# A change to a kernel

A Trainium2 kernel in Tile. Each change is traced through the code before it is run; then its result is given, and at the end why.

## The inputs

From the reference program:

~~~python
kernel_name = 'mk_gnn_preln_d1_gnn_r8_954763'
_drawn_inputs = setup_inputs
def setup_inputs(seed: int=0):
    np.random.seed(seed)
    _w = jnp.asarray
    def _rec_inputs():
        import jax
        import jax.numpy as jnp
        _gk = jax.random.key(seed)
        x = -0.000202 + 1 * jax.random.normal(jax.random.fold_in(_gk, 1), (12500, 128), jnp.float32)
        src = jax.random.randint(jax.random.fold_in(_gk, 2), (400000,), 0, 12500, jnp.int32)
        dst = jax.random.randint(jax.random.fold_in(_gk, 3), (400000,), 0, 12500, jnp.int32)
        _o = jnp.argsort(dst, stable=True)
        src = src[_o]
        dst = dst[_o]
        return (x, src, dst)
    x, src, dst = _rec_inputs()
    def _L0_gnn_setup():
        import jax, jax.numpy as jnp
        import numpy as np
        N_NODES = 6250
        N_EDGES = 100000
        DIM = 128
        BN_EPS = 1e-05
        key = jax.random.key(seed)
        ks = jax.random.split(key, 12)
        d = DIM
        s = 1.0 / np.sqrt(d)
        x = jax.random.normal(ks[0], (N_NODES, d), dtype=jnp.float32)
        edge_index = jax.random.randint(ks[1], (2, N_EDGES), 0, N_NODES, dtype=jnp.int64)
        W_msg = jax.random.uniform(ks[2], (d, d), jnp.float32, -s, s)
        b_msg = jax.random.uniform(ks[3], (d,), jnp.float32, -s, s)
        sa = 1.0 / np.sqrt(2 * d)
        W_att = jax.random.uniform(ks[4], (2 * d, 1), jnp.float32, -sa, sa)
        b_att = jax.random.uniform(ks[5], (1,), jnp.float32, -sa, sa)
        W_ih = jax.random.uniform(ks[6], (3 * d, d), jnp.float32, -s, s)
        b_ih = jax.random.uniform(ks[7], (3 * d,), jnp.float32, -s, s)
        W_hh = jax.random.uniform(ks[8], (3 * d, d), jnp.float32, -s, s)
        b_hh = jax.random.uniform(ks[9], (3 * d,), jnp.float32, -s, s)
        gamma = jnp.ones((d,), jnp.float32)
        beta = jnp.zeros((d,), jnp.float32)
        return {'x': x, 'edge_index': edge_index, 'W_msg': W_msg, 'b_msg': b_msg, 'W_att': W_att, 'b_att': b_att, 'W_ih': W_ih, 'b_ih': b_ih, 'W_hh': W_hh, 'b_hh': b_hh, 'gamma': gamma, 'beta': beta}
    _L0_gnn_all = _L0_gnn_setup()
    _L0_gnn_in = {k: v for k, v in _L0_gnn_all.items() if k in ('W_msg', 'b_msg', 'W_att', 'b_att', 'W_ih', 'b_ih', 'W_hh', 'b_hh', 'gamma', 'beta')}
    del _L0_gnn_all
    return {'x': x, 'src': src, 'dst': dst, 'L0_gnn_W_msg': _L0_gnn_in['W_msg'], 'L0_gnn_b_msg': _L0_gnn_in['b_msg'], 'L0_gnn_W_att': _L0_gnn_in['W_att'], 'L0_gnn_b_att': _L0_gnn_in['b_att'], 'L0_gnn_W_ih': _L0_gnn_in['W_ih'], 'L0_gnn_b_ih': _L0_gnn_in['b_ih'], 'L0_gnn_W_hh': _L0_gnn_in['W_hh'], 'L0_gnn_b_hh': _L0_gnn_in['b_hh'], 'L0_gnn_gamma': _L0_gnn_in['gamma'], 'L0_gnn_beta': _L0_gnn_in['beta']}
def setup_inputs(seed=0):
    import zlib
    import numpy as np
    out = dict(_drawn_inputs(seed))
    spreads = {'L0_gnn_gamma': (1.0, 0.2), 'L0_gnn_beta': (0.0, 0.1)}
    factors = {'L0_gnn_b_ih': 4.688, 'L0_gnn_b_hh': 4.889}
    for name, (base, spread) in spreads.items():
        noise = np.random.default_rng([zlib.crc32(name.encode()), seed]).standard_normal(out[name].shape)
        drawn = base * np.exp(spread * noise) if base else spread * noise
        out[name] = jnp.asarray(drawn.astype(out[name].dtype))
    for name, factor in factors.items():
        out[name] = (out[name] * factor).astype(out[name].dtype)
    return out
~~~

## The kernel

This version passes the check below.

~~~python
from contextlib import ExitStack
import concourse.bass as bass
import concourse.tile as tile
from concourse import mybir
from concourse._compat import with_exitstack
F32 = mybir.dt.float32
BF16 = mybir.dt.bfloat16
I32 = mybir.dt.int32
AF = mybir.ActivationFunctionType
OP = mybir.AluOpType
PSUM = bass.MemoryType.PSUM
DRAM = bass.MemoryType.DRAM
N = 12500
D = 128
E = 400000
P = 128
NB = -(-N // P)
NBF = N // P
REM = N - NBF * P
NCH = E // P
G = 512
NG = -(-N // G)
TW = 130
LN_EPS = 1e-5
BN_EPS = 1e-5
PER = N // NCH
XB = 44
D0 = XB * P
SL = 64
NT0 = -(-(P // PER * XB + 47) // P)
W = 96
C0 = (D0 - W // 2) // PER
T0 = C0 // P
NT = NCH // P
RT = NCH - NT * P
HH = NB // 2
NSTEP = 16
LAG = 5
K4 = 4
NC4 = -(-(NCH - C0) // K4) * K4
XAHEAD = 4
AHEAD = 8
HOT = [-13 + 7 * i // 2 for i in range(NSTEP // 2)]
CAHEAD = 2
EARLY = 80
def win0(c):
    return min(max(PER * c + 2 - W // 2, D0), N - W)
def rows(ap, offset, dims):
    return bass.AP(tensor=ap.tensor, offset=ap.offset + offset, ap=dims)
@with_exitstack
def gnn_kernel(ctx: ExitStack, tc: tile.TileContext, x, src, dst, w_msg, b_msg, w_att, b_att,
               w_ih, b_ih, w_hh, b_hh, gamma, beta, pairs, out):
    nc = tc.nc
    const = ctx.enter_context(tc.tile_pool(name="const", bufs=1))
    dram = ctx.enter_context(tc.tile_pool(name="dram", bufs=1, space=DRAM))
    table = dram.tile([N, TW], F32, name="table")
    hTd = dram.tile([P, N], F32, name="hTd")
    hnd = dram.tile([P, N], F32, name="hnd")
    lhd = dram.tile([P, XB * 2 * SL], BF16, name="lhd")
    aggd = dram.tile([N + P, D], F32, name="aggd")
    jp = const.tile([P, P], I32, name="jp")
    nc.gpsimd.iota(jp, pattern=[[1, P]], base=0, channel_multiplier=-1)
    ident = const.tile([P, P], F32, name="ident")
    nc.vector.tensor_scalar(ident, jp, 0.0, None, op0=OP.is_equal)
    iw = const.tile([P, W, 2], BF16, name="iw")
    nc.gpsimd.iota(iw, pattern=[[1, W], [0, 2]], base=0, channel_multiplier=0,
                   allow_small_or_imprecise_dtypes=True)
    ilo = const.tile([P, P, 2], BF16, name="ilo")
    nc.gpsimd.iota(ilo, pattern=[[1, P], [0, 2]], base=1, channel_multiplier=0,
                   allow_small_or_imprecise_dtypes=True)
    ihi = const.tile([P, NB, 2], BF16, name="ihi")
    nc.gpsimd.iota(ihi, pattern=[[P, NB], [0, 2]], base=0, channel_multiplier=0,
                   allow_small_or_imprecise_dtypes=True)
    wcat = const.tile([P, TW], F32, name="wcat")
    bcat = const.tile([P, TW], F32, name="bcat")
    nc.vector.memset(bcat, 0.0)
    onec = const.tile([P, 1], F32, name="onec")
    nc.vector.memset(onec, 1.0)
    epsc = const.tile([P, 1], F32, name="epsc")
    nc.vector.memset(epsc, LN_EPS)
    nc.scalar.dma_start(wcat[:, 0:D], w_msg)
    nc.scalar.dma_start(wcat[:, D:D + 1], w_att[0:D, :])
    nc.scalar.dma_start(wcat[:, D + 1:D + 2], w_att[D:2 * D, :])
    nc.scalar.dma_start(bcat[:, 0:D], rows(b_msg, 0, [[0, P], [1, D]]))
    nc.scalar.dma_start(bcat[:, D:D + 1], rows(b_att, 0, [[0, P], [1, 1]]))
    wa2 = const.tile([P, P], F32, name="wa2")
    nc.vector.tensor_copy(wa2, wcat[:, D + 1:D + 2].to_broadcast([P, P]))
    braw = const.tile([P, 6], F32, name="braw")
    gb = const.tile([P, 2], F32, name="gb")
    brz = const.tile([P, 2], F32, name="brz")
    wT = const.tile([P, 6, P], F32, name="wT")
    stats = const.tile([P, NG, 6], F32, name="stats")
    NCNT = XB // 4 + 1
    cnt = const.tile([P, NCNT], F32, name="cnt")
    okay = const.tile([1, 1], I32, name="okay")
    tab = const.tile([P, NB, TW], F32, name="tab")
    dloc = const.tile([P, NC4], BF16, name="dloc")
    sidx = const.tile([P, NCH - C0], I32, name="sidx")
    def group(g):
        return g * G, min(G, N - g * G)
    def blocks(n):
        return [(j, min(P, n - j * P)) for j in range(-(-n // P))]
    with tc.tile_pool(name="edges", bufs=1) as ep, tc.tile_pool(name="ell", bufs=4) as lp4, \
            tc.tile_pool(name="eps", bufs=2, space=PSUM) as eps, \
            tc.tile_pool(name="ln", bufs=3) as lp, \
            tc.tile_pool(name="lps", bufs=3, space=PSUM) as lps:
        smp = ep.tile([P, NT0], I32, name="smp")
        with nc.allow_non_contiguous_dma(reason="one in 128"):
            nc.sync.dma_start(smp, rows(dst, 0, [[P, P], [P * P, NT0]]))
        smf = ep.tile([P, NT0], F32, name="smf")
        nc.vector.tensor_copy(smf, smp)
        sbc = ep.tile([P, NT0 * P], F32, name="sbc")
        for t0 in range(0, NT0, 4):
            ps = eps.tile([P, 4 * P], F32, name="ps")
            n = min(4, NT0 - t0)
            for t in range(n):
                nc.tensor.matmul(ps[:, t * P:(t + 1) * P],
                                 smf[:, t0 + t:t0 + t + 1].to_broadcast([P, P]), ident,
                                 start=True, stop=True)
            nc.scalar.copy(sbc[:, t0 * P:(t0 + n) * P], ps[:, :n * P])
        pcol = ep.tile([P, XB], F32, name="pcol")
        nc.gpsimd.iota(pcol, pattern=[[P, XB]], base=0, channel_multiplier=1,
                       allow_small_or_imprecise_dtypes=True)
        ones = ep.tile([P, P], F32, name="ones")
        nc.vector.memset(ones, 1.0)
        rowf = ep.tile([P, XB], F32, name="rowf")
        rowi = ep.tile([P, XB], I32, name="rowi")
        offf = ep.tile([P, XB], F32, name="offf")
        offi = ep.tile([P, XB], I32, name="offi")
        base = ep.tile([P, XB], F32, name="base")
        nc.gpsimd.iota(base, pattern=[[P // PER, XB]], base=-16, channel_multiplier=0,
                       allow_small_or_imprecise_dtypes=True)
        nc.vector.tensor_scalar(base, base, -1.0, None, op0=OP.max)
        QS = XB // 4
        rts = {}
        def edge_rows(i):
            q = slice(i * QS, i * QS + QS)
            for b in range(q.start, q.stop):
                k0, k1 = max(32 * b - 15, 0), 32 * b + 47
                junk = lp4.tile([P, P], F32, name="junk")
                nc.vector.scalar_tensor_tensor(junk[:, :k1 - k0], sbc[:, k0:k1], pcol[:, b:b + 1],
                                               ones[:, :k1 - k0], op0=OP.is_lt, op1=OP.mult,
                                               accum_out=rowf[:, b:b + 1])
            nc.vector.tensor_add(rowf[:, q], rowf[:, q], base[:, q])
            nc.vector.tensor_scalar(rowf[:, q], rowf[:, q], 0.0, None, op0=OP.max)
            nc.vector.tensor_copy(rowi[:, q], rowf[:, q])
            for b in range(q.start, q.stop):
                rts[b] = lp4.tile([P, P], I32, name="rt", bufs=2 * QS + 2)
                nc.gpsimd.indirect_dma_start(
                    out=rts[b], out_offset=None, in_=dst.rearrange("(r c) -> r c", c=P),
                    in_offset=bass.IndirectOffsetOnAxis(ap=rowi[:, b:b + 1], axis=0))
        def offsets(i):
            q = slice(i * QS, i * QS + QS)
            for b in range(q.start, q.stop):
                junk = lp4.tile([P, P], F32, name="junk")
                nc.vector.scalar_tensor_tensor(junk, rts[b], pcol[:, b:b + 1], ones,
                                               op0=OP.is_lt, op1=OP.mult,
                                               accum_out=offf[:, b:b + 1])
            nc.vector.scalar_tensor_tensor(offf[:, q], rowf[:, q], float(P), offf[:, q],
                                           op0=OP.mult, op1=OP.add)
            nc.vector.tensor_scalar(offf[:, q], offf[:, q], float(E - SL), 2.0,
                                    op0=OP.min, op1=OP.mult)
            nc.vector.tensor_copy(offi[:, q], offf[:, q])
        stack = ep.tile([P, SL], F32, name="stack")
        nc.vector.tensor_add(stack, ident[:, 0:SL], ident[:, SL:P])
        diag = []
        for i in range(2):
            t = ep.tile([P, 4, 2, P], F32, name=f"diag{i}")
            nc.vector.memset(t, 0.0)
            diag.append(t)
        raws = {}
        def edge_slots(i):
            raws[i] = lp4.tile([P, 4, SL, 2], I32, name="raw")
            for j in range(4):
                nc.gpsimd.indirect_dma_start(
                    out=raws[i][:, j, :, :].rearrange("p s t -> p (s t)"), out_offset=None,
                    in_=pairs,
                    in_offset=bass.IndirectOffsetOnAxis(ap=offi[:, 4 * i + j:4 * i + j + 1], axis=0))
        def parts(i):
            raw, dg, b0 = raws[i], diag[i % 2], 4 * i
            hit = lp4.tile([P, 4, SL], F32, name="hit")
            nc.vector.scalar_tensor_tensor(
                hit, raw[:, :, :, 1], 0.0, pcol[:, b0:b0 + 4, None].to_broadcast([P, 4, SL]),
                op0=OP.add, op1=OP.is_equal, accum_out=cnt[:, i:i + 1])
            lo = lp4.tile([P, 4, SL], I32, name="lo")
            nc.vector.tensor_scalar(lo, raw[:, :, :, 0], P - 1, None, op0=OP.bitwise_and)
            for h in range(2):
                r = slice(h * SL, (h + 1) * SL)
                nc.vector.scalar_tensor_tensor(dg[r, :, 0, r], lo[r], 1.0, hit[r],
                                               op0=OP.add, op1=OP.mult)
                nc.vector.tensor_sub(dg[r, :, 1, r], raw[r, :, :, 0], lo[r])
            ps = eps.tile([P, 4 * P], F32, name="ps")
            for j in range(8):
                nc.tensor.matmul(ps[:, j * SL:(j + 1) * SL], dg[:, j // 2, j % 2, :], stack,
                                 start=True, stop=True)
            lh = lp4.tile([P, 4 * P], BF16, name="lhw")
            nc.scalar.copy(lh, ps)
            nc.scalar.dma_start(lhd[:, b0 * P:b0 * P + 4 * P], lh)
        nc.vector.memset(tab[:, NBF, :], 0.0)
        xts = {}
        def load_x(g):
            n0, n = group(g)
            full = n // P
            xts[g] = lp.tile([P, 4, D], F32, name="xt", bufs=XAHEAD + 2)
            nc.sync.dma_start(xts[g][:, 0:full, :],
                              x[n0:n0 + full * P, :].rearrange("(t p) d -> p t d", p=P))
            if n % P:
                nc.sync.dma_start(xts[g][:n % P, full, :], x[n0 + full * P:n0 + n, :])
        for g in range(XAHEAD):
            load_x(g)
        def table_rows(g):
            n0, n = group(g)
            bl = blocks(n)
            nb = len(bl)
            full = n // P
            if g + XAHEAD < NG:
                load_x(g + XAHEAD)
            xt = xts[g]
            mv = lp.tile([P, 4, 2], F32, name="mv")
            for j, k in bl:
                st = lp.tile([P, 6], F32, name="st")
                nc.vector.bn_stats(st[:k], xt[:k, j, :])
                nc.vector.bn_aggr(mv[:k, j, :], st[:k])
            rstd = lp.tile([P, 4, 1], F32, name="rstd")
            nmr = lp.tile([P, 4, 1], F32, name="nmr")
            for j0, j1, k in ((0, full, P), (full, nb, n % P)):
                if j0 == j1:
                    continue
                r = rstd[:k, j0:j1, :]
                nc.scalar.activation(r, mv[:k, j0:j1, 1:2], AF.Sqrt, bias=epsc[:k])
                nc.vector.reciprocal(r, r)
                nc.vector.scalar_tensor_tensor(nmr[:k, j0:j1, :], mv[:k, j0:j1, 0:1], -1.0, r,
                                               op0=OP.mult, op1=OP.mult)
            ht = lp.tile([P, 4, D], F32, name="ht")
            pt = lps.tile([P, G], F32, name="pt")
            for j, k in bl:
                nc.scalar.activation(ht[:k, j, :], xt[:k, j, :], AF.Relu,
                                     bias=nmr[:k, j, :], scale=rstd[:k, j, :])
                nc.tensor.transpose(pt[:, j * P:j * P + k], ht[:k, j, :], ident[:k, :k])
            hT = lp.tile([P, G], F32, name="hT")
            nc.scalar.copy(hT[:, :n], pt[:, :n])
            nc.sync.dma_start(hTd[:, n0:n0 + n], hT[:, :n])
            b0 = n0 // P
            for j0 in range(0, nb, 2):
                pm = lps.tile([P, 2, TW], F32, name="pm")
                for j, k in bl[j0:j0 + 2]:
                    nc.tensor.matmul(pm[:k, j - j0, :], hT[:, j * P:j * P + k], wcat,
                                     start=True, stop=True)
                ks = [k for _, k in bl[j0:j0 + 2]]
                if len(set(ks)) == 1:
                    nc.vector.tensor_add(tab[:ks[0], b0 + j0:b0 + j0 + len(ks), :],
                                         pm[:ks[0], :len(ks), :],
                                         bcat[:ks[0], None, :].to_broadcast([ks[0], len(ks), TW]))
                else:
                    for j, k in bl[j0:j0 + 2]:
                        nc.vector.tensor_add(tab[:k, b0 + j, :], pm[:k, j - j0, :], bcat[:k, :])
            nc.sync.dma_start(table[n0:n0 + full * P, :].rearrange("(t p) d -> p t d", p=P),
                              tab[:, b0:b0 + full, :])
            if n % P:
                nc.sync.dma_start(table[n0 + full * P:n0 + n, :], tab[:n % P, b0 + full, :])
        steps = [(edge_rows, 0), (edge_rows, 1), None, (offsets, 0), (edge_rows, 2), None, None,
                 (offsets, 1), (edge_rows, 3), None, None, (edge_slots, 0), (edge_slots, 1), None,
                 (offsets, 2), None, (parts, 0), (offsets, 3), (edge_slots, 2), None]
        for i in range(3, XB // 4):
            steps += [(edge_slots, i), (parts, i - 2), None] + [None] * (i % 3 == 0)
        steps += [(parts, XB // 4 - 2), (parts, XB // 4 - 1)]
        g = 0
        for s in steps:
            if s is not None:
                s[0](s[1])
            elif g < NG:
                table_rows(g)
                g += 1
        while g < NG:
            table_rows(g)
            g += 1
        w0 = ep.tile([P, NCH - C0], F32, name="w0")
        nc.gpsimd.iota(w0, pattern=[[PER, NCH - C0]], base=PER * C0 + 2 - W // 2,
                       channel_multiplier=0, allow_small_or_imprecise_dtypes=True)
        nc.vector.tensor_scalar(w0, w0, float(D0), float(N - W), op0=OP.max, op1=OP.min)
        if NC4 > NCH - C0:
            nc.vector.memset(dloc[:, NCH - C0:NC4], -1.0)
        for name, e in (("s", src), ("d", dst)):
            nt = NT - T0
            raw = ep.tile([P, nt + 1, P], I32, name="raw_e")
            nc.sync.dma_start(raw[:, 0:nt, :], rows(e, T0 * P * P, [[P, P], [P * P, nt], [1, P]]))
            nc.sync.dma_start(raw[:RT, nt, :], rows(e, NT * P * P, [[P, RT], [1, P]]))
            f = ep.tile([P, nt + 1, P], F32, name="f_e")
            nc.vector.tensor_copy(f[:, 0:nt, :], raw[:, 0:nt, :])
            nc.vector.tensor_copy(f[:RT, nt, :], raw[:RT, nt, :])
            for t0 in range(0, nt + 1, 4):
                ps = eps.tile([P, 4 * P], F32, name="ps")
                n = 0
                for t in range(t0, min(t0 + 4, nt + 1)):
                    k = P if t < nt else RT
                    nc.tensor.transpose(ps[:, n:n + k], f[:k, t, :], ident[:k, :k])
                    n += k
                c = (T0 + t0) * P - C0
                o = max(0, -c)
                cs = slice(c + o, c + n)
                if name == "s":
                    nc.vector.tensor_copy(sidx[:, cs], ps[:, o:n])
                else:
                    nc.vector.tensor_sub(dloc[:, cs], ps[:, o:n], w0[:, cs])
        ge = ep.tile([P, NCH - C0], F32, name="ge")
        dl = dloc[:, 0:NCH - C0]
        nc.vector.tensor_scalar(ge, dl, 0.0, None, op0=OP.is_ge)
        nc.vector.scalar_tensor_tensor(w0, dl, float(W), ge, op0=OP.is_lt, op1=OP.mult,
                                       accum_out=cnt[:, NCNT - 1:NCNT])
        tot = ep.tile([P, 1], F32, name="tot")
        nc.vector.tensor_reduce(tot, cnt, axis=mybir.AxisListType.X, op=OP.add)
        pc = eps.tile([P, 4 * P], F32, name="ps")
        nc.tensor.matmul(pc[0:1, 0:1], tot, onec, start=True, stop=True)
        nc.vector.tensor_copy(okay, pc[0:1, 0:1])
        wraw = ep.tile([P, 6, D], F32, name="wraw")
        nc.scalar.dma_start(wraw[:, 0:3, :], w_ih.rearrange("(g p) d -> p g d", p=P))
        nc.scalar.dma_start(wraw[:, 3:6, :], w_hh.rearrange("(g p) d -> p g d", p=P))
        with nc.allow_non_contiguous_dma(reason="a few vectors"):
            nc.scalar.dma_start(braw[:, 0:3], b_ih.rearrange("(g p) -> p g", p=P))
            nc.scalar.dma_start(braw[:, 3:6], b_hh.rearrange("(g p) -> p g", p=P))
            nc.scalar.dma_start(gb[:, 0:1], rows(gamma, 0, [[1, P], [1, 1]]))
            nc.scalar.dma_start(gb[:, 1:2], rows(beta, 0, [[1, P], [1, 1]]))
        nc.vector.tensor_add(brz, braw[:, 0:2], braw[:, 3:5])
        for i in range(6):
            t = eps.tile([P, 4 * P], F32, name="ps")
            nc.tensor.transpose(t[:, :P], wraw[:, i, :], ident)
            nc.vector.tensor_copy(wT[:, i, :], t[:, :P])
    def gru_steps(pool, psum, tag, g, agg, keep=None):
        n0, n = group(g)
        h = pool.tile([P, G], F32, name="gh")[:, :n]
        nc.sync.dma_start(h, hTd[:, n0:n0 + n])
        def gate(wi, wh):
            ps = psum.tile([P, G], F32, name="gp", tag=tag)[:, :n]
            if wh is not None:
                nc.tensor.matmul(ps, wT[:, wh, :], h, start=True, stop=wi is None)
            if wi is not None:
                nc.tensor.matmul(ps, wT[:, wi, :], agg, start=wh is None, stop=True)
            return ps
        r = pool.tile([P, G], F32, name="r")[:, :n]
        z = pool.tile([P, G], F32, name="z")[:, :n]
        nc.scalar.activation(r, gate(0, 3), AF.Sigmoid, bias=brz[:, 0:1])
        yield
        nc.vector.scalar_tensor_tensor(r, gate(None, 5), braw[:, 5:6], r, op0=OP.add, op1=OP.mult)
        yield
        nc.vector.tensor_add(r, gate(2, None), r)
        nc.scalar.activation(r, r, AF.Tanh, bias=braw[:, 2:3])
        yield
        nc.scalar.activation(z, gate(1, 4), AF.Sigmoid, bias=brz[:, 1:2])
        yield
        nc.vector.tensor_sub(h, h, r)
        nc.vector.tensor_mul(h, h, z)
        hn = h if keep is None else keep[:, n0:n0 + n]
        nc.vector.tensor_add(hn, h, r)
        nc.vector.bn_stats(stats[:, g, :], hn)
        if keep is None:
            nc.sync.dma_start(hnd[:, n0:n0 + n], hn)
    def gru(*args):
        for _ in gru_steps(*args):
            pass
    def load_rows(t, g):
        n0, n = group(g)
        full = n // P
        nc.sync.dma_start(t[:, 0:full, :],
                          x[n0:n0 + full * P, :].rearrange("(t p) d -> p t d", p=P))
        if n % P:
            nc.sync.dma_start(t[:n % P, full, :], x[n0 + full * P:n0 + n, :])
    def affine(pool):
        mv = pool.tile([P, 2], F32, name="bmv", bufs=1)
        nc.vector.bn_aggr(mv, stats)
        a = pool.tile([P, 2], F32, name="ba", bufs=1)
        nc.vector.tensor_scalar(a[:, 0:1], mv[:, 1:2], BN_EPS, None, op0=OP.add)
        nc.scalar.activation(a[:, 0:1], a[:, 0:1], AF.Sqrt)
        nc.vector.reciprocal(a[:, 0:1], a[:, 0:1])
        nc.vector.tensor_mul(a[:, 0:1], a[:, 0:1], gb[:, 0:1])
        nc.vector.tensor_mul(a[:, 1:2], mv[:, 0:1], a[:, 0:1])
        nc.vector.tensor_sub(a[:, 1:2], gb[:, 1:2], a[:, 1:2])
        return a
    def finish(psum, g, a, y, xr):
        n0, n = group(g)
        full = n // P
        if g % 3 == 2:
            nc.vector.tensor_scalar(y, y, a[:, 0:1], a[:, 1:2], op0=OP.mult, op1=OP.add)
        else:
            nc.scalar.activation(y, y, AF.Identity, bias=a[:, 1:2], scale=a[:, 0:1])
        pt = psum.tile([P, 4, P], F32, name="py")
        for j, k in blocks(n):
            nc.tensor.transpose(pt[:k, j, :], y[:, j * P:j * P + k], ident)
        nc.vector.tensor_add(xr[:, 0:full, :], pt[:, 0:full, :], xr[:, 0:full, :])
        eng = nc.sync if g % 2 else nc.scalar
        eng.dma_start(out[n0:n0 + full * P, :].rearrange("(t p) d -> p t d", p=P), xr[:, 0:full, :])
        if n % P:
            k = n % P
            nc.vector.tensor_add(xr[:k, full, :], pt[:k, full, :], xr[:k, full, :])
            eng.dma_start(out[n0 + full * P:n0 + n, :], xr[:k, full, :])
    with tc.tile_pool(name="main", bufs=1) as mp, tc.tile_pool(name="gath", bufs=16) as gp, \
            tc.tile_pool(name="gps", bufs=2, space=PSUM) as gps, \
            tc.tile_pool(name="aps", bufs=1, space=PSUM) as aps:
        def counted(hp, op, cps, mps):
            bufs = [hp.tile([P, HH, P], F32, name=f"att{i}") for i in range(3)]
            a2 = acc = agg = lh = None
            hot = {}
            cnts = {}
            nxt = (0, 0)
            off = NSTEP + LAG
            for s in range(2 * XB * NSTEP + 2 * off):
                k, t = divmod(s, NSTEP)
                b, h = divmod(k, 2)
                if b < XB:
                    if (b % 4, h, t) == (0, 0, 0):
                        hb = mp.tile([P, G], F32, name="hb")
                        nc.sync.dma_start(hb, hTd[:, b * P:b * P + G])
                        a2 = mps.tile([P, G], F32, name="a2d")
                        nc.tensor.matmul(a2, wa2, hb, start=True, stop=True)
                    o = b % 4 * P
                    for i in range(HH * t // NSTEP, HH * (t + 1) // NSTEP):
                        j = h * HH + i
                        nc.scalar.activation(bufs[k % 3][:, i, :], a2[:, o:o + P], AF.Sigmoid,
                                             bias=tab[:, j, D:D + 1])
                while nxt[0] < XB and off - CAHEAD + nxt[0] * 2 * NSTEP + HOT[nxt[1]] <= s:
                    b, i = nxt
                    if (b % 4, i) == (0, 0):
                        lh = mp.tile([P, 4, 2, SL], BF16, name="lh", bufs=2)
                        nc.sync.dma_start(lh, lhd[:, b * P:b * P + 4 * P])
                    ol = op.tile([P, 4, P, 2], BF16, name="ol")
                    oh = op.tile([P, 4, NB, 2], BF16, name="oh")
                    for o, io, j, n in ((ol, ilo, 0, P), (oh, ihi, 1, NB)):
                        nc.vector.tensor_tensor(
                            o, io[:, None, :, :].to_broadcast([P, 4, n, 2]),
                            lh[:, b % 4, j, 8 * i:8 * i + 8].rearrange("p (a o f) -> p a o f", a=4, o=1)
                            .to_broadcast([P, 4, n, 2]), op=OP.is_equal)
                    hot[b, i] = ol, oh
                    nxt = (b, i + 1) if i < NSTEP // 2 - 1 else (b + 1, 0)
                k, t = divmod(s - off + CAHEAD, NSTEP)
                b, h = divmod(k, 2)
                if 0 <= b < XB:
                    e, i = t % 2, t // 2
                    ol, oh = hot[b, i]
                    r = slice(e * SL, e * SL + SL)
                    c = cps.tile([P, 8, HH], F32, name="c", tag="ring")
                    for j in range(8):
                        u, f = divmod(j, 2)
                        nc.tensor.matmul(c[:, j, :], ol[r, u, :, f],
                                         oh[r, u, h * HH:(h + 1) * HH, f], start=True, stop=True)
                    cnts[k, t] = c
                k, t = divmod(s - off, NSTEP)
                if (k, t) in cnts:
                    c = cnts.pop((k, t))
                    d0 = t % 2 * SL + t // 2 * 8
                    av = bufs[k % 3][:, :, d0:d0 + 8]
                    nc.vector.tensor_mul(av, c.rearrange("p f s -> p s f"), av)
                k, t = divmod(s - 2 * off, NSTEP)
                b, h = divmod(k, 2)
                if b >= 0:
                    if (h, t) == (0, 0):
                        acc = mps.tile([P, P], F32, name="dacc")
                    n = NSTEP - 2 if h == 0 else NSTEP
                    u = t - NSTEP + n
                    for i in range(max(HH * u // n, 0), max(HH * (u + 1) // n, 0)):
                        j = h * HH + i
                        nc.tensor.matmul(acc, tab[:, j, 0:D], bufs[k % 3][:, i, :],
                                         start=j == 0, stop=j == NB - 1)
                    if (h, t) == (1, NSTEP - 1):
                        o = b % 4 * P
                        if o == 0:
                            agg = mp.tile([P, G], F32, name="aggc")
                        nc.vector.tensor_copy(agg[:, o:o + P], acc)
                        if o + P == G:
                            todo.append(gru_steps(mp, cps, "ring", b // 4, agg))
                yield
        fin = {}
        todo = []
        gts = {}
        def gather(c):
            gts[c] = gp.tile([P, TW], F32, name="gt")
            nc.gpsimd.indirect_dma_start(
                out=gts[c], out_offset=None, in_=table,
                in_offset=bass.IndirectOffsetOnAxis(ap=sidx[:, c - C0:c - C0 + 1], axis=0))
        def gathered(cps):
            for c in range(C0, C0 + AHEAD):
                gather(c)
            last = {}
            for c in range(C0, NCH):
                for g in range(win0(c) // G, (win0(c) + W - 1) // G + 1):
                    last[g] = c
            acc = {}
            a2, s = None, -G
            for c0 in range(C0, NCH, K4):
                cs = range(c0, min(c0 + K4, NCH))
                oh = gp.tile([P, K4 // 2, W, 2], BF16, name="oh4", bufs=2)
                nc.vector.tensor_tensor(
                    oh, iw[:, None, :, :].to_broadcast([P, K4 // 2, W, 2]),
                    dloc[:, c0 - C0:c0 - C0 + K4].rearrange("p (a o f) -> p a o f", a=K4 // 2, o=1)
                    .to_broadcast([P, K4 // 2, W, 2]), op=OP.is_equal)
                sg = gp.tile([P, K4, W], F32, name="sg", bufs=3)
                for c in cs:
                    if c + AHEAD < NCH:
                        gather(c + AHEAD)
                    v = win0(c)
                    if v + W > s + G:
                        s = v
                        n = min(G, N - s)
                        hw = mp.tile([P, G], F32, name="hw")
                        nc.sync.dma_start(hw[:, :n], hTd[:, s:s + n])
                        a2 = aps.tile([P, G], F32, name="a2g")
                        nc.tensor.matmul(a2[:, :n], wa2, hw[:, :n], start=True, stop=True)
                    nc.scalar.activation(sg[:, c - c0, :], a2[:, v - s:v - s + W], AF.Sigmoid,
                                         bias=gts[c][:, D:D + 1])
                    if c == cs[-1]:
                        m = len(cs)
                        if m == K4:
                            nc.vector.tensor_mul(
                                sg.rearrange("p (a f) w -> p a f w", f=2),
                                oh.rearrange("p a w f -> p a f w"),
                                sg.rearrange("p (a f) w -> p a f w", f=2))
                        else:
                            for i in range(m):
                                nc.vector.tensor_mul(sg[:, i, :], oh[:, i // 2, :, i % 2], sg[:, i, :])
                    yield
                for c in cs:
                    gt = gts.pop(c)
                    v = win0(c)
                    g0, g1 = v // G, (v + W - 1) // G
                    for g in range(g0, g1 + 1):
                        lo, hi = max(v, g * G), min(v + W, g * G + G)
                        first = g not in acc
                        if first:
                            acc[g] = gps.tile([P, G], F32, name="acc")
                        nc.tensor.matmul(acc[g][:, lo - g * G:hi - g * G], gt[:, 0:D],
                                         sg[:, c - c0, lo - v:hi - v], start=first,
                                         stop=last[g] == c, skip_group_check=True)
                    for g in (g0, g1) if g1 > g0 else (g0,):
                        if last[g] == c:
                            n = group(g)[1]
                            ag = mp.tile([P, G], F32, name="agg")
                            nc.vector.tensor_copy(ag[:, :n], acc[g][:, :n])
                            if fin:
                                todo.append(gru_steps(mp, fin["ps"], "gp", g, ag[:, :n], fin["hn"]))
                            else:
                                todo.append(gru_steps(mp, cps, "ring", g, ag[:, :n]))
                                fin_from[0] = g + 1
        def work():
            if todo and next(todo[0], todo) is todo:
                todo.pop(0)
        fin_from = [XB // 4]
        with tc.tile_pool(name="half", bufs=1) as hp, tc.tile_pool(name="hot", bufs=9) as op, \
                tc.tile_pool(name="cps", bufs=3, space=PSUM) as cps, \
                tc.tile_pool(name="mps", bufs=1, space=PSUM) as mps:
            na = 2 * XB * NSTEP + 2 * (NSTEP + LAG)
            nb = NCH - C0 - EARLY
            cn, gs = counted(hp, op, cps, mps), gathered(cps)
            done = 0
            for i in range(nb):
                next(gs)
                work()
                while done < na * (i + 1) // nb:
                    next(cn)
                    done += 1
            while todo:
                work()
        with tc.tile_pool(name="fin", bufs=1) as fp, tc.tile_pool(name="fps", bufs=2, space=PSUM) as fps:
            fin["hn"] = fp.tile([P, N], F32, name="hn")
            fin["ps"] = fps
            xs = fp.tile([P, NB, D], F32, name="xs")
            for g in range(fin_from[0]):
                n0, n = group(g)
                nc.sync.dma_start(fin["hn"][:, n0:n0 + n], hnd[:, n0:n0 + n])
            for g in range(NG):
                load_rows(xs[:, 4 * g:min(4 * g + 4, NB), :], g)
            for _ in gs:
                work()
            while todo:
                work()
            a = affine(fp)
            for g in range(NG):
                n0, n = group(g)
                finish(fps, g, a, fin["hn"][:, n0:n0 + n], xs[:, 4 * g:min(4 * g + 4, NB), :])
    rv = nc.values_load(okay[0:1, 0:1], min_val=0, max_val=E)
    with tc.If(rv < E):
        with tc.tile_pool(name="sl", bufs=2) as sp, \
                tc.tile_pool(name="slp", bufs=1, space=PSUM) as sps:
            zero = sp.tile([P, D], F32, name="zero", bufs=1)
            nc.vector.memset(zero, 0.0)
            for r0 in range(0, N + P, P):
                k = min(P, N + P - r0)
                nc.sync.dma_start(aggd[r0:r0 + k, :], zero[:k])
            before = sp.tile([P, P], F32, name="before", bufs=1)
            nc.vector.tensor_scalar(before, jp, 0.0, None, op0=OP.is_lt)
            dump = sp.tile([P, 1], F32, name="dump", bufs=1)
            nc.gpsimd.iota(dump, pattern=[[0, 1]], base=N, channel_multiplier=1,
                           allow_small_or_imprecise_dtypes=True)
            with tc.For_i(0, E, P) as e0:
                si = sp.tile([P, 1], I32, name="si")
                di = sp.tile([P, 1], I32, name="di")
                with nc.allow_non_contiguous_dma(reason="one index per partition"):
                    nc.sync.dma_start(si, src[bass.ds(e0, P)].rearrange("(p o) -> p o", o=1))
                    nc.sync.dma_start(di, dst[bass.ds(e0, P)].rearrange("(p o) -> p o", o=1))
                gs = sp.tile([P, TW], F32, name="gs")
                gd = sp.tile([P, TW], F32, name="gd")
                ga = sp.tile([P, D], F32, name="ga")
                for t, tab, i in ((gs, table, si), (gd, table, di), (ga, aggd, di)):
                    nc.gpsimd.indirect_dma_start(
                        out=t, out_offset=None, in_=tab,
                        in_offset=bass.IndirectOffsetOnAxis(ap=i[:, 0:1], axis=0))
                att = sp.tile([P, 1], F32, name="att")
                nc.scalar.activation(att, gs[:, D:D + 1], AF.Sigmoid, bias=gd[:, D + 1:D + 2])
                nc.vector.tensor_scalar(gs[:, 0:D], gs[:, 0:D], att, None, op0=OP.mult)
                df = sp.tile([P, 1], F32, name="df")
                nc.vector.tensor_copy(df, di)
                db = sp.tile([P, P], F32, name="db")
                nc.vector.tensor_copy(db, df.to_broadcast([P, P]))
                pd = sps.tile([P, P], F32, name="pd")
                nc.tensor.transpose(pd, db, ident)
                eq = sp.tile([P, P], F32, name="eq")
                nc.vector.tensor_scalar(eq, pd, df, None, op0=OP.is_equal)
                pm = sps.tile([P, D], F32, name="pms")
                nc.tensor.matmul(pm, eq, gs[:, 0:D], start=True, stop=True)
                nc.vector.tensor_add(ga, pm, ga)
                nf = sp.tile([P, 1], F32, name="nf")
                nc.vector.scalar_tensor_tensor(db, eq, 1.0, before, op0=OP.mult, op1=OP.mult,
                                               accum_out=nf)
                dd = sp.tile([P, 1], F32, name="ddi")
                nc.vector.tensor_scalar(nf, nf, 1.0, None, op0=OP.min)
                nc.vector.tensor_sub(dd, dump, df)
                nc.vector.tensor_mul(dd, dd, nf)
                wi = sp.tile([P, 1], I32, name="wi")
                nc.vector.tensor_add(wi, dd, df)
                nc.gpsimd.indirect_dma_start(
                    out=aggd, out_offset=bass.IndirectOffsetOnAxis(ap=wi[:, 0:1], axis=0),
                    in_=ga, in_offset=None)
        with tc.tile_pool(name="sg", bufs=2) as sp, \
                tc.tile_pool(name="sgp", bufs=1, space=PSUM) as sps:
            for g in range(NG):
                n0, n = group(g)
                at = sp.tile([P, 4, D], F32, name="at")
                pt = sps.tile([P, G], F32, name="ptr")
                for j, k in blocks(n):
                    nc.sync.dma_start(at[:k, j, :], aggd[n0 + j * P:n0 + j * P + k, :])
                    nc.tensor.transpose(pt[:, j * P:j * P + k], at[:k, j, :], ident[:k, :k])
                agg = sp.tile([P, G], F32, name="agg2")
                nc.vector.tensor_copy(agg[:, :n], pt[:, :n])
                gru(sp, sps, "gp", g, agg[:, :n])
            a = affine(sp)
            for g in range(NG):
                n0, n = group(g)
                y = sp.tile([P, G], F32, name="y")
                nc.sync.dma_start(y[:, :n], hnd[:, n0:n0 + n])
                xr = sp.tile([P, 4, D], F32, name="xr")
                load_rows(xr, g)
                finish(sps, g, a, y[:, :n], xr)
_INS = ["x", "src", "dst", "L0_gnn_W_msg", "L0_gnn_b_msg", "L0_gnn_W_att", "L0_gnn_b_att", "L0_gnn_W_ih",
        "L0_gnn_b_ih", "L0_gnn_W_hh", "L0_gnn_b_hh", "L0_gnn_gamma", "L0_gnn_beta"]
def kernel(**inputs):
    import numpy as _np
    import concourse.bacc as _bacc
    import concourse.tile as _tile
    from concourse.bass_utils import run_bass_kernel_spmd as _run
    nc = _bacc.Bacc("TRN2", target_bir_lowering=False, num_devices=1)
    arrays, args = {}, []
    for name in _INS:
        a = _np.ascontiguousarray(inputs[name])
        arrays[f"in_{name}"] = a
        args.append(nc.dram_tensor(f"in_{name}", a.shape, mybir.dt.from_np(a.dtype), kind="ExternalInput").ap())
    pairs = _np.ascontiguousarray(_np.stack([inputs["src"], inputs["dst"]], axis=-1).reshape(-1, 1))
    arrays["in_pairs"] = pairs
    args.append(nc.dram_tensor("in_pairs", pairs.shape, mybir.dt.from_np(pairs.dtype), kind="ExternalInput").ap())
    args.append(nc.dram_tensor("out_0", (N, D), F32, kind="ExternalOutput").ap())
    with _tile.TileContext(nc) as tc:
        gnn_kernel(tc, *args)
    r = _run(nc, [arrays], core_ids=[0])
    return r.results[0]["out_0"]
~~~

## The check

Each version is built for the chip and then run in the instruction-level simulator with its race detector on. The run must end, and the outputs must be finite and agree with the reference within bounds. A version can fail by a data race, a semaphore race, a deadlock, NaN or inf, wrong values, a read of memory that it has not written, or a refusal by the build. The simulator fills memory that was never written with NaN and refuses most reads of bytes that still belong to an earlier tile. Tile gives a tile its slot at its first write; tiles of one tag take their slots in the order in which the code first writes them, while other ready work may be reordered; a deadlock over slots is found when the kernel is built.

## Change 1, to the kernel above

~~~diff
--- before.py
+++ after.py
@@ -28,20 +28,22 @@
 D0 = XB * P
 SL = 64
 NT0 = -(-(P // PER * XB + 47) // P)
-W = 96
+GW = G - 92
+NS = XB // 4 + -(-(N - D0) // GW)
+W = 92
 C0 = (D0 - W // 2) // PER
 T0 = C0 // P
 NT = NCH // P
 RT = NCH - NT * P
 HH = NB // 2
-NSTEP = 16
-LAG = 5
+NSTEP = 8
+LAG = 2
 K4 = 4
 NC4 = -(-(NCH - C0) // K4) * K4
 XAHEAD = 4
 AHEAD = 8
-HOT = [-13 + 7 * i // 2 for i in range(NSTEP // 2)]
-CAHEAD = 2
+HOT = [(-13 + 7 * i // 2) // 2 for i in range(NSTEP)]
+CAHEAD = 1
 EARLY = 80
 def win0(c):
     return min(max(PER * c + 2 - W // 2, D0), N - W)
@@ -89,7 +91,7 @@
     gb = const.tile([P, 2], F32, name="gb")
     brz = const.tile([P, 2], F32, name="brz")
     wT = const.tile([P, 6, P], F32, name="wT")
-    stats = const.tile([P, NG, 6], F32, name="stats")
+    stats = const.tile([P, NS, 6], F32, name="stats")
     NCNT = XB // 4 + 1
     cnt = const.tile([P, NCNT], F32, name="cnt")
     okay = const.tile([1, 1], I32, name="okay")
@@ -98,6 +100,11 @@
     sidx = const.tile([P, NCH - C0], I32, name="sidx")
     def group(g):
         return g * G, min(G, N - g * G)
+    def span(g):
+        if g < XB // 4:
+            return group(g)
+        n0 = D0 + (g - XB // 4) * GW
+        return n0, min(GW, N - n0)
     def blocks(n):
         return [(j, min(P, n - j * P)) for j in range(-(-n // P))]
     with tc.tile_pool(name="edges", bufs=1) as ep, tc.tile_pool(name="ell", bufs=4) as lp4, \
@@ -326,7 +333,7 @@
             nc.tensor.transpose(t[:, :P], wraw[:, i, :], ident)
             nc.vector.tensor_copy(wT[:, i, :], t[:, :P])
     def gru_steps(pool, psum, tag, g, agg, keep=None):
-        n0, n = group(g)
+        n0, n = span(g)
         h = pool.tile([P, G], F32, name="gh")[:, :n]
         nc.sync.dma_start(h, hTd[:, n0:n0 + n])
         def gate(wi, wh):
@@ -393,7 +400,7 @@
             nc.vector.tensor_add(xr[:k, full, :], pt[:k, full, :], xr[:k, full, :])
             eng.dma_start(out[n0 + full * P:n0 + n, :], xr[:k, full, :])
     with tc.tile_pool(name="main", bufs=1) as mp, tc.tile_pool(name="gath", bufs=16) as gp, \
-            tc.tile_pool(name="gps", bufs=2, space=PSUM) as gps, \
+            tc.tile_pool(name="gps", bufs=1, space=PSUM) as gps, \
             tc.tile_pool(name="aps", bufs=1, space=PSUM) as aps:
         def counted(hp, op, cps, mps):
             bufs = [hp.tile([P, HH, P], F32, name=f"att{i}") for i in range(3)]
@@ -429,31 +436,32 @@
                             lh[:, b % 4, j, 8 * i:8 * i + 8].rearrange("p (a o f) -> p a o f", a=4, o=1)
                             .to_broadcast([P, 4, n, 2]), op=OP.is_equal)
                     hot[b, i] = ol, oh
-                    nxt = (b, i + 1) if i < NSTEP // 2 - 1 else (b + 1, 0)
+                    nxt = (b, i + 1) if i < NSTEP - 1 else (b + 1, 0)
                 k, t = divmod(s - off + CAHEAD, NSTEP)
                 b, h = divmod(k, 2)
                 if 0 <= b < XB:
-                    e, i = t % 2, t // 2
-                    ol, oh = hot[b, i]
-                    r = slice(e * SL, e * SL + SL)
-                    c = cps.tile([P, 8, HH], F32, name="c", tag="ring")
-                    for j in range(8):
-                        u, f = divmod(j, 2)
-                        nc.tensor.matmul(c[:, j, :], ol[r, u, :, f],
-                                         oh[r, u, h * HH:(h + 1) * HH, f], start=True, stop=True)
-                    cnts[k, t] = c
+                    ol, oh = hot[b, t]
+                    for e in range(2):
+                        r = slice(e * SL, e * SL + SL)
+                        c = cps.tile([P, 8, HH], F32, name="c", tag="ring")
+                        for j in range(8):
+                            u, f = divmod(j, 2)
+                            nc.tensor.matmul(c[:, j, :], ol[r, u, :, f],
+                                             oh[r, u, h * HH:(h + 1) * HH, f], start=True, stop=True)
+                        cnts[k, t, e] = c
                 k, t = divmod(s - off, NSTEP)
-                if (k, t) in cnts:
-                    c = cnts.pop((k, t))
-                    d0 = t % 2 * SL + t // 2 * 8
-                    av = bufs[k % 3][:, :, d0:d0 + 8]
-                    nc.vector.tensor_mul(av, c.rearrange("p f s -> p s f"), av)
+                for e in range(2):
+                    if (k, t, e) in cnts:
+                        c = cnts.pop((k, t, e))
+                        d0 = e * SL + t * 8
+                        av = bufs[k % 3][:, :, d0:d0 + 8]
+                        nc.vector.tensor_mul(av, c.rearrange("p f s -> p s f"), av)
                 k, t = divmod(s - 2 * off, NSTEP)
                 b, h = divmod(k, 2)
                 if b >= 0:
                     if (h, t) == (0, 0):
                         acc = mps.tile([P, P], F32, name="dacc")
-                    n = NSTEP - 2 if h == 0 else NSTEP
+                    n = NSTEP - 1 if h == 0 else NSTEP
                     u = t - NSTEP + n
                     for i in range(max(HH * u // n, 0), max(HH * (u + 1) // n, 0)):
                         j = h * HH + i
@@ -478,11 +486,8 @@
         def gathered(cps):
             for c in range(C0, C0 + AHEAD):
                 gather(c)
-            last = {}
-            for c in range(C0, NCH):
-                for g in range(win0(c) // G, (win0(c) + W - 1) // G + 1):
-                    last[g] = c
-            acc = {}
+            home = {c: min((win0(c) - D0) // GW, NS - XB // 4 - 1) for c in range(C0, NCH)}
+            acc = before = None
             a2, s = None, -G
             for c0 in range(C0, NCH, K4):
                 cs = range(c0, min(c0 + K4, NCH))
@@ -519,31 +524,34 @@
                 for c in cs:
                     gt = gts.pop(c)
                     v = win0(c)
-                    g0, g1 = v // G, (v + W - 1) // G
-                    for g in range(g0, g1 + 1):
-                        lo, hi = max(v, g * G), min(v + W, g * G + G)
-                        first = g not in acc
-                        if first:
-                            acc[g] = gps.tile([P, G], F32, name="acc")
-                        nc.tensor.matmul(acc[g][:, lo - g * G:hi - g * G], gt[:, 0:D],
-                                         sg[:, c - c0, lo - v:hi - v], start=first,
-                                         stop=last[g] == c, skip_group_check=True)
-                    for g in (g0, g1) if g1 > g0 else (g0,):
-                        if last[g] == c:
-                            n = group(g)[1]
-                            ag = mp.tile([P, G], F32, name="agg")
-                            nc.vector.tensor_copy(ag[:, :n], acc[g][:, :n])
-                            if fin:
-                                todo.append(gru_steps(mp, fin["ps"], "gp", g, ag[:, :n], fin["hn"]))
-                            else:
-                                todo.append(gru_steps(mp, cps, "ring", g, ag[:, :n]))
-                                fin_from[0] = g + 1
+                    g = home[c]
+                    o = v - D0 - g * GW
+                    first, end = g != home.get(c - 1), g != home.get(c + 1)
+                    if first:
+                        acc = gps.tile([P, G], F32, name="acc")
+                    nc.tensor.matmul(acc[:, o:o + W], gt[:, 0:D], sg[:, c - c0, :],
+                                     start=first, stop=end, skip_group_check=True)
+                    if end:
+                        m = o + W
+                        ag = mp.tile([P, G], F32, name="agg", bufs=2)
+                        nc.vector.tensor_copy(ag[:, :m], acc[:, :m])
+                        if before is not None:
+                            k = before[1] - GW
+                            nc.vector.tensor_add(ag[:, :k], ag[:, :k], before[0][:, GW:GW + k])
+                        before = ag, m
+                        g += XB // 4
+                        n = span(g)[1]
+                        if fin:
+                            todo.append(gru_steps(mp, fin["ps"], "gp", g, ag[:, :n], fin["hn"]))
+                        else:
+                            todo.append(gru_steps(mp, cps, "ring", g, ag[:, :n]))
+                            fin_from[0] = g + 1
         def work():
             if todo and next(todo[0], todo) is todo:
                 todo.pop(0)
         fin_from = [XB // 4]
         with tc.tile_pool(name="half", bufs=1) as hp, tc.tile_pool(name="hot", bufs=9) as op, \
-                tc.tile_pool(name="cps", bufs=3, space=PSUM) as cps, \
+                tc.tile_pool(name="cps", bufs=4, space=PSUM) as cps, \
                 tc.tile_pool(name="mps", bufs=1, space=PSUM) as mps:
             na = 2 * XB * NSTEP + 2 * (NSTEP + LAG)
             nb = NCH - C0 - EARLY
@@ -562,7 +570,7 @@
             fin["ps"] = fps
             xs = fp.tile([P, NB, D], F32, name="xs")
             for g in range(fin_from[0]):
-                n0, n = group(g)
+                n0, n = span(g)
                 nc.sync.dma_start(fin["hn"][:, n0:n0 + n], hnd[:, n0:n0 + n])
             for g in range(NG):
                 load_rows(xs[:, 4 * g:min(4 * g + 4, NB), :], g)
@@ -629,8 +637,8 @@
                     in_=ga, in_offset=None)
         with tc.tile_pool(name="sg", bufs=2) as sp, \
                 tc.tile_pool(name="sgp", bufs=1, space=PSUM) as sps:
-            for g in range(NG):
-                n0, n = group(g)
+            for g in range(NS):
+                n0, n = span(g)
                 at = sp.tile([P, 4, D], F32, name="at")
                 pt = sps.tile([P, G], F32, name="ptr")
                 for j, k in blocks(n):
~~~

### Trace

1. Hunks in order.
   - Constants: GW=420, NS=11+ceil(6868/420)=11+17=28, W 96→92, NSTEP 8, LAG 2, CAHEAD 1, HOT with eight entries.
   - `stats` gets 28 rows. `span(g)` is new and is used in `gru_steps`, the `hnd` reload and the fallback.
   - Pool `gps` goes 2→1 buffer and `cps` 3→4.
   - `counted`: two `c` tiles per step (e=0,1), keys `(k,t,e)`, `n = NSTEP - 1`.
   - `gathered`: `home` replaces `last`; there is one `acc` per group, `agg` has bufs=2, and `before` carries the overlap.

2. Derived numbers. D0=5632, PER=4, C0=(5632-46)//4=1396, as before, so T0=10, NT0 and the `sidx`/`dloc` sizes do not move. NC4=1732. `win0(c)` is 4c-44 clipped to 5632..12408, and `w0` uses base 4·1396+2-46 with the same clip, so `dloc` agrees with `win0`.

3. Does W=92 lose edges? For 400000 sorted uniform draws the position deviation scales as 12500/632=19.8 nodes. The window leaves about 44 each way, so an escape has a chance near 2·exp(-9.9), about 1e-4. An escape lowers `cnt`, hence `okay`, and the `tc.If(rv < E)` path redoes the result. Closed.

4. Groups in `gathered`. `home[c]=min((win0-D0)//420,16)`.
   - c=1396: v=5632, g=0, o=0, `start=True`.
   - The last chunk of group 0 has v-D0=416, so o+W=508 ≤ 512, inside one bank.
   - The next chunk has v-D0=420, g=1, o=0.
   - At the end v=12408, g=6776//420=16, o=56, m=148, and `span(27)` gives n0=12352, n=148.
   
   Offsets are always multiples of 4, so every group begins at column 0 and its windows cover 0..m without gaps.

5. Is a column read unwritten or wrongly accumulated? The Trainium skill's PSUM page says `first_mm` clears the bits of the whole bank over the written quadrants, and a later matmul overwrites where the bit is clear and adds where it is set. Group 1's first matmul writes 0..91; the next covers 4..95, adding to 4..91 and overwriting 92..95. No other group is open in that bank. The copy reads `acc[:, :m]`, all written. Closed.

6. Carry. At group 1's end k=508-420=88: `ag[:, :k]` adds `before[0][:, 420:508]`, nodes D0+420..D0+507, which are group 1's columns 0..87. Group 0's GRU takes only `ag[:, :420]`. For group 16, m=148 exceeds 88. Since 508 < 840, no node reaches a third group. The name `before` is assigned inside `gathered`, so it is local and does not touch the fallback's tile.

7. Slots of `acc` and `agg`. With one `acc` buffer, group g+1's first matmul follows the copy of group g in the code, and that copy needs only earlier work. The third `ag` takes the slot of the first, whose readers are its GRU and one add. Groups are about 105 chunks apart, while a GRU needs about five `work()` calls. The last gap is 26 chunks, but ag16 takes ag14's slot. Closed.

8. Timing in `counted`, off=10. Buffer k gets its sigmoids at s=8k..8k+7, its multiplies at 8k+10..8k+17, and is consumed at 8k+20..8k+27. Buffer k+3 shares the memory and is written from 8k+24.
   - Does it overwrite unconsumed rows? For h=0, row i is consumed at t'=1+i//7. Rows 42..48 are consumed at 8k+27 and rewritten at 8k+31 (range(42,49) at t=7).
   - For h=1 both ranges split by 49t/8, four steps apart.
   
   Consumption of row 0 at 8k+20 or later follows the last multiply at 8k+17. The final k=87 is consumed at s=703+20=723, and na=704+20=724 steps. Closed.

9. Hot tiles. HOT = -7,-5,-3,-2,0,2,4,5. Tile (b,i) is built at 9+16b+HOT[i] and first used at 9+16b+i; HOT[i] ≤ i and the build precedes use within a step. Its last use is 17+16b+i. The ninth later tile, (b+1,i+1), is built at 25+16b+HOT[i+1]: for i=0 that is 20 against 17, and for i=6 it is 30 against 23. For i=7 it is (b+2,0) at 34 against 24. Nine buffers suffice. `8 * i:8 * i + 8` ends at 64.

10. Columns and row tiles. The new pair (t,e) gives d0=e*64+8t, covering all 128 columns once. Each `c` holds 8·49·4=1568 bytes, with independent start/stop matmuls. Could e=0 and e=1, on different row tiles, collide? The Trainium skill's PSUM page warns about two row tiles in one bank; here each is its own tile and so its own bank. Reuse waits on the multiply that reads the matmuls. Closed.

11. Ring with four slots. In plain steps c(s,0) takes the slot of c(s-2,0), read in step s-1. Steps run at 724/1649=0.44 per iteration, so up to three gate tiles may fall between steps. A third gate could then take the slot of c(s-1,0), whose multiply stands later in the code. Is that a cycle? The multiply needs c(s-1,0) and the sigmoids of k, all earlier in the code. Those sigmoids need consumption of k-3, which needs `dacc`, freed by the copy to `aggc`, whose old readers are gates about 64 steps earlier and earlier in the ring. Step s's sigmoids go to a buffer one or two ahead of the multiply's, so they are not awaited. The multiply is ready independent work that may be moved forward, so there is no cycle.

12. PSUM banks: gps 1 + aps 1 + cps 4 + mps 2 = 8. In the last phase: 1+1+fps 2·2=6. Both fit in eight.

13. SBUF in the first main phase, bytes per partition:
   - const: `tab` 50960, `sidx` 6916, `dloc` 3464, `wT` 3072, the rest 4620; 69032.
   - main: nine 2048-byte units (hb, lh pair, aggc, hw, two agg, gh, r, z); 18432.
   - gath: 8320+1472+4416=14208.
   - half: 3·25088=75264. hot: 9·3616=32544.
   
   The sum is 209480, and about 700 more if each tile is rounded to 32 bytes: 210180. The Trainium skill's SBUF page gives about 208 KiB usable, 212992. It fits by about 2.8 KB. The last phase is 69032+18432+14208+50000+50176=201848 plus small tiles.

14. Statistics and `hnd`. Groups 0..10 come from `counted`, 11..27 from `gathered`, so all 28 rows of `stats` are written before `bn_aggr`. Unequal sizes (512, 420, 148) replace 512 and 212, and each is even. `fin_from` counts spans: after 1649 calls group index 14 has ended, giving 26, and `span` reloads exactly those columns. The later spans land in `fin["hn"]` through `keep`, and `finish` reads by `group` over columns 0..12499, fully covered. `gru` for the last `ring` groups is drained by `while todo` before `cps` closes.

15. Fallback. `span` 420 yields blocks 128,128,128,36, and 148 yields 128,20; these fit `at` and `ptr`, and `aggd` rows stay within N. Its `hnd` writes tile 0..12499.

16. Weighing. No fault was found. The riskiest accesses are the carried overlap, closed by `k = before[1] - GW` with m=508, and the four-slot ring, closed by the multiply depending only on earlier work. The residual risks are the narrow SBUF margin and the slot order with several gates between steps. The forecast is a pass.

Verdict before the run: it passes the check (chance of passing: 88 in 100).

### Result

The version passed the check.

## Why change 1 passed

A near version read memory that it had not written, or went out of bounds:

~~~text
RuntimeError: Attempt to read data for psum tensor acc_4701 (id: 211) accessed memory that's potentially conflicting with
  - acc_2134 (line 531, id: 106)
~~~

From that version to this one:

~~~diff
--- before.py
+++ after.py
@@ -29,7 +29,7 @@
 SL = 64
 NT0 = -(-(P // PER * XB + 47) // P)
-GW = G - 96
+GW = G - 92
 NS = XB // 4 + -(-(N - D0) // GW)
-W = 96
+W = 92
 C0 = (D0 - W // 2) // PER
 T0 = C0 // P
@@ -537,6 +537,7 @@
                         nc.vector.tensor_copy(ag[:, :m], acc[:, :m])
                         if before is not None:
-                            nc.vector.tensor_add(ag[:, :G - GW], ag[:, :G - GW], before[:, GW:])
-                        before = ag
+                            k = before[1] - GW
+                            nc.vector.tensor_add(ag[:, :k], ag[:, :k], before[0][:, GW:GW + k])
+                        before = ag, m
                         g += XB // 4
                         n = span(g)[1]
~~~

The easiest place to break is the copy `nc.vector.tensor_copy(ag[:, :m], acc[:, :m])`, which reads a group's accumulator from column 0. Each group's first window must therefore start there.

With `W = 92`, `win0` gives 4c-44. D0=5632 and `GW`=420 are multiples of 4, as is the upper clip 12408, so `o = v - D0 - g * GW` starts at 0 in every group. Steps of 4 under 92-wide windows then leave no gap up to `m`.

The near version had `W = 96` and `GW`=416, so `win0` gives 4c-46. After the clipped windows, v-D0 runs 2, 6, ..., 414, then 418. Group 1 then opens at o=2, and columns 0 and 1 of its new `acc` are never written. The copy reads them in a slot that an earlier `acc` held, which is the message: a read of `acc_4701` conflicting with `acc_2134`. Likely these are the tiles of groups 1 and 0.

The `k` lines remove another bad read there (not run): m was 414+96=510, while `before[:, GW:]` went to 512. Now m=508 and the add stops there.

The deciding rule, that the simulator refuses most reads of bytes that still belong to an earlier tile, comes from the stated check and the message. The offsets come from the code.

On a chip. No chip run of this version is shown, and a pass in the simulator leaves that open.

The trace in hindsight. The forecast was right. Step 4 decided it: "every group begins at column 0", with 416 as group 0's last offset and 420 as the next group's first. Step 5 tied this to the copy of `acc[:, :m]`, and step 6 bounded the carry at column 508. One detail of step 11 is false: the old readers of `aggc` are not gates about 64 steps earlier. The slot is written again at the end of the next block, 16 steps after the previous tile was filled, so those gates lie fewer than 16 steps back. They still stand earlier in the code, so the step's conclusion holds. The recount agrees on the 88 carried columns, 724 steps, index 14 ended after 1649 calls, and 209480 bytes. Step 11 partly rested on a guess, that the multiply "may be moved forward". The pass settles that no slot deadlock arises in the build and that the SBUF total fits. It does not show that the `tc.If` path ran.

To carry over. When sliding windows accumulate into a fresh tile per group, compute the first and last offset of a middle group, including the residue that the half-width gives to the window start. The first group may be clipped to 0 and hide a gap that later groups have.
